# A change to a kernel

A Trainium2 kernel in raw Bass. Each change is traced through the code before it is run; then its result is given, and at the end why.

## The inputs

From the reference program:

~~~python
kernel_name = 'mk_adj_resnorm_d1_adj_r2_fb550d'
_drawn_inputs = setup_inputs
def setup_inputs(seed: int=0):
    np.random.seed(seed)
    _w = jnp.asarray
    def _rec_inputs():
        import jax
        import jax.numpy as jnp
        _gk = jax.random.key(seed)
        x = 7.22e-05 + 1 * jax.random.normal(jax.random.fold_in(_gk, 1), (2048, 512), jnp.float32)
        _w = (1.0 + jnp.arange(2048, dtype=jnp.float32)) ** (-0.5)
        _w = _w / _w.mean()
        _pij = jnp.clip(0.000976562 * _w[:, None] * _w[None, :], 0.0, 1.0)
        _a = jax.random.uniform(jax.random.fold_in(_gk, 2), (2048, 2048)) < _pij
        _a = jnp.logical_or(_a, jnp.swapaxes(_a, -1, -2))
        _a = jnp.logical_or(_a, jnp.eye(2048, dtype=bool))
        _af = _a.astype(jnp.float32)
        _d = jnp.maximum(_af.sum(-1), 1.0) ** (-0.5)
        _af = _af * _d[..., :, None] * _d[..., None, :]
        adj = _af
        return (x, adj)
    x, adj = _rec_inputs()
    def _L0_gnn_setup():
        import jax, jax.numpy as jnp
        import numpy as np
        N = 4096
        D = 512
        def adjacent_mat(adj):
            adj = adj + jnp.eye(adj.shape[0], dtype=adj.dtype)
            deg = jnp.sum(adj, axis=1)
            dinv = jnp.where(deg > 0, deg ** (-0.5), 0.0).astype(adj.dtype)
            return dinv[:, None] * adj * dinv[None, :]
        key = jax.random.key(seed)
        k1, k2 = jax.random.split(key)
        x = jax.random.normal(k1, (N, D), dtype=jnp.float32)
        Coefficient2 = 1e-08 * jnp.ones((N, N), dtype=jnp.float32)
        A = jax.random.uniform(k2, (N, N), dtype=jnp.float32)
        return {'x': x, 'Coefficient2': Coefficient2, 'A': A}
    _L0_gnn_all = _L0_gnn_setup()
    _L0_gnn_in = {k: v for k, v in _L0_gnn_all.items() if k in ()}
    del _L0_gnn_all
    return {'x': x, 'adj': adj}
def setup_inputs(seed=0):
    import zlib
    import numpy as np
    out = dict(_drawn_inputs(seed))
    spreads = {}
    factors = {}
    for name, (base, spread) in spreads.items():
        noise = np.random.default_rng([zlib.crc32(name.encode()), seed]).standard_normal(out[name].shape)
        drawn = base * np.exp(spread * noise) if base else spread * noise
        out[name] = jnp.asarray(drawn.astype(out[name].dtype))
    for name, factor in factors.items():
        out[name] = (out[name] * factor).astype(out[name].dtype)
    return out
~~~

## The kernel

This version passes the check below.

~~~python
def build(nc, x, adj, out):
    from contextlib import ExitStack
    import concourse.bass as bass
    from concourse import mybir
    F32, F32R = mybir.dt.float32, mybir.dt.float32r
    ALU = mybir.AluOpType
    ACT = mybir.ActivationFunctionType
    AXIS = mybir.AxisListType
    P = 128
    N, D = x.shape
    NB = N // P
    G = 4
    NR = NB - G
    CB = 4
    NC = NB // CB
    S = 32
    NS = P // S
    SLOTS = 6
    KEPT = 4
    F = 4
    PANEL = NB * P * F
    LOT = G * P * F
    EPS = 1e-5
    TINY = 1e-30
    REST = [3, 2, 1] + list(range(NR - 1, G - 1, -1))
    MADE = list(range(NR, NB)) + [0] + REST
    GROUPS = [3, 0, 2, 1]
    a_rows = adj.rearrange("(b p) (n c) -> b p n c", p=P, c=P)
    a_cols = adj.rearrange("(k p) (m c) -> m p k c", p=P, c=P)
    a_strips = adj.rearrange("(m q u) (g s c) -> m s q u g c", u=NS, q=S, s=NS, c=P)
    x_rows = x.rearrange("(b p) d -> b p d", p=P)
    out_rows = out.rearrange("(b p) d -> b p d", p=P)
    ctx = ExitStack()
    with ctx:
        place = [1152]
        def at(name, shape, dt, offset):
            return nc.alloc_sbuf_tensor_at(name, shape, dt, offset=offset)
        def room(size):
            offset = place[0]
            place[0] += -(-size // 32) * 32
            return offset
        def sb(name, shape, dt):
            size = F
            for n in shape[1:]:
                size *= n
            return at(name, shape, dt, room(size))
        def sem(name):
            return ctx.enter_context(nc.semaphore(name))
        u_hi = sb("u_hi", [P, NB, D], F32R)
        u_lo_at = room(NB * D * F)
        u_lo = at("u_lo", [P, NB, D], F32R, u_lo_at)
        u_x = at("u_x", [P, NB, D], F32, u_lo_at)
        store_at = room((NR - 1) * PANEL)
        store = at("store", [P, NR - 1, NB, P], F32, store_at)
        store_lo = at("store_lo", [P, NR - 1, NB, P], F32R, store_at)
        w_hi_at = room(2 * PANEL)
        w_hi = at("w_hi", [P, 2, NB, P], F32R, w_hi_at)
        early_at = place[0]
        col_slots = [sb(f"col_slot{j}", [P, NB - 2 - j, P], F32) for j in range(3)]
        c0_at = room(PANEL)
        c0 = at("c0", [P, NB, P], F32, c0_at)
        c0_lo = at("c0_lo", [P, NB, P], F32R, c0_at)
        col_acc = sb("col_acc", [P, NB - 1, P], F32)
        lots_at = room(KEPT * 2 * LOT)
        lots_s, lots_r = [[at(f"lots_{name}{j}", [P, n, 2, G, P], dt, where) for j, (n, where) in
                           enumerate(((KEPT, lots_at), (SLOTS - KEPT, w_hi_at + PANEL)))]
                          for name, dt in (("s", F32), ("r", F32R))]
        w_next = at("w_next", [P, NB, P], F32R, early_at)
        x_res = at("x_res", [P, 2, D], F32, early_at)
        y_out = at("y_out", [P, 2, D], F32, early_at + 2 * D * F)
        z3_at = early_at + PANEL
        z0_at = z3_at + 2 * CB * D * F
        z_raw_at = z0_at + 2 * CB * D * F
        z_raw = at("z_raw", [P, 2, 2, D], F32R, z_raw_at)
        assert z_raw_at + 2 * 2 * D * F <= place[0]
        def panel_at(p):
            return store_at + (p - 1) * PANEL
        z = {g: at(f"z{g}", [P, 2, CB, D], F32R, where) for g, where in
             ((3, z3_at), (0, z0_at), (2, panel_at(2)), (1, panel_at(10)))}
        strips = [at(f"strips{j}", [P, NS, NC, P], F32, panel_at(p)) for j, p in enumerate((1, 9))]
        turned = [at(f"turned{j}", [P, NB, P], F32, panel_at(p)) for j, p in enumerate((8, 7))]
        w2_lo = [at(f"w2_lo{j}", [P, NB, P], F32R, panel_at(p)) for j, p in enumerate((6, 5))]
        ident = sb("ident", [P, P], F32)
        ident2 = sb("ident2", [P, P], F32)
        ones = sb("ones", [P, 1], F32)
        mhalf = sb("mhalf", [P, 1], F32)
        part_sum = sb("part_sum", [P, NB, 5], F32)
        row_sum = sb("row_sum", [P, NB], F32)
        deg = sb("deg", [P, NB], F32)
        deg_pos = sb("deg_pos", [P, NB], F32)
        deg_safe = sb("deg_safe", [P, NB], F32)
        deg_pow = sb("deg_pow", [P, NB], F32)
        dinv = sb("dinv", [P, NB], F32)
        dinv_half = sb("dinv_half", [P, NB], F32)
        stats = sb("stats", [P, 2, 6], F32)
        mean_var = sb("mean_var", [P, 2, 2], F32)
        var_eps = sb("var_eps", [P, 2], F32)
        rstd = sb("rstd", [P, 2], F32)
        ps = ctx.enter_context(nc.psum_tensor("ps", [P, 8, CB * P], F32))
        acc_last = [ps[:, m] for m in range(G)]
        acc_first = ps[:, G]
        csum = ps[:, G + 1]
        tp = [ps[:, n].rearrange("p (b c) -> p b c", c=P) for n in (G + 2, G + 3)]
        parked = [ps[:, m].rearrange("p (b c) -> p b c", c=P) for m in range(G)]
        acc_rest = [ps[:, G + 3], csum, ps[:, G + 2], ps[:, 0]]
        acc2 = [ps[:, 1], ps[:, 2]]
        s_const = sem("constants_made")
        s_ident = sem("ident_made")
        s_in = [sem(f"step_loaded{k}") for k in range(NB)]
        s_in0 = [sem(f"step0_half_loaded{h}") for h in range(2)]
        s_x = [sem(f"x_loaded{k}") for k in range(NB)]
        s_tc = sem("cols_transposed")
        s_add = sem("row_chunk_added")
        s_c0 = sem("col0_chunk_added")
        s_d0 = sem("col0_diag_added")
        s_diag = sem("store_diag_added")
        s_diagl = sem("lot_diag_added")
        s_tm = sem("row_mirrored_in_psum")
        s_mir = sem("mirror_stored")
        s_mhi = sem("corner_hi_ready")
        s_mlo = sem("corner_lo_ready")
        s_near = sem("next_col_acc_made")
        s_ca = sem("last_col_acc_made")
        s_cb = sem("col_acc_made")
        s_ones = sem("col_sum_in_psum")
        s_rsum = sem("row_summed")
        s_deg = sem("deg_made")
        s_safe = sem("deg_safe_made")
        s_pos = sem("deg_pos_made")
        s_pow = sem("deg_pow_made")
        s_dinv = sem("dinv_made")
        s_dhalf = sem("dinv_half_made")
        s_uh = sem("u_hi_ready")
        s_ul = sem("u_lo_ready")
        s_whi = sem("lot_hi_ready")
        s_wlo = sem("lot_lo_ready")
        s_p0hi = sem("panel0_hi_ready")
        s_p0lo = sem("panel0_lo_ready")
        s_prod = sem("step_multiplied")
        s_hi = sem("rest_hi_ready")
        s_lo = sem("rest_lo_ready")
        s_mm = sem("rest_panel_done")
        s_zh = sem("z_hi_ready")
        s_zl = sem("z_lo_ready")
        s_zstrip = [sem(f"z_in_strips{j}") for j in range(2)]
        s_row2 = [sem(f"strips_loaded{j}") for j in range(2)]
        s_at = sem("strips_turned")
        s_hi2 = sem("hi2_ready")
        s_lo2 = sem("lo2_ready")
        s_mm2 = sem("panel2_done")
        s_xres = [sem(f"xres_loaded{j}") for j in range(2)]
        s_res = sem("residual_added")
        s_stat = sem("stats_made")
        s_var = sem("var_made")
        s_veps = sem("var_eps_made")
        s_rstd = sem("rstd_made")
        s_y = sem("y_normalised")
        s_out = [sem(f"out_stored{j}") for j in range(2)]
        block = ctx.enter_context(nc.Block())
        def slot_of(k):
            return KEPT + k if k < SLOTS - KEPT else k % KEPT
        def lot(k, lots, part):
            j = slot_of(k)
            return lots[0][:, j, part] if j < KEPT else lots[1][:, j - KEPT, part]
        def lot_sum(k):
            return lot(k, lots_s, 0)
        def lot_lo(k):
            return lot(k, lots_r, 0)
        def lot_hi(k):
            return lot(k, lots_r, 1)
        def row(k, b0, b1):
            if b1 == 1:
                return c0[:, 0:1]
            if b0 >= NR:
                return lot_sum(k)[:, b0 - NR:b1 - NR]
            return store[:, b0 - 1:b1 - 1, k]
        def col(k, b0, b1):
            return c0[:, b0:b1] if k == 0 else col_slots[(k - 1) % 3][:, b0 - k - 1:b1 - k - 1]
        def chunks_of(k):
            if k == 0:
                return [(0, 1), (1, 5), (5, 9), (9, NR), (NR, NB)]
            return [(b, min(b + CB, NR)) for b in range(k, NR, CB)] + [(max(k, NR), NB)]
        def chunk_at(k):
            return sum(len(chunks_of(j)) for j in range(k))
        def mirrors_of(k):
            return [(i, max(b0, k + 1), b1) for i, (b0, b1) in enumerate(chunks_of(k)) if b1 > k + 1]
        def mirror_at(k):
            return sum(len(mirrors_of(j)) for j in range(1, min(k, NR)))
        MIRRORS = mirror_at(NR)
        FIRST = chunks_of(0)[1:]
        FIRST = [(0, FIRST[0][1])] + FIRST[1:]
        def first_group(k):
            return next(n for n, (b0, b1) in enumerate(FIRST) if b0 <= k < b1)
        def near_chunk(k):
            return chunk_at(k) + next(i for i, (b0, b1) in enumerate(chunks_of(k)) if b0 <= k + 1 < b1) + 1
        def last_part(k):
            return (max(k + 2, NR), NB) if k + 2 < NB else None
        def main_part(k):
            return (k + 2, NR) if k + 2 < NR else None
        def last_parts(k):
            return sum(last_part(j) is not None for j in range(k))
        def main_parts(k):
            return sum(main_part(j) is not None for j in range(k))
        def hi_of(n):
            return w_next if n == 1 else w_hi[:, (n + 1) % 2 if n == 0 else n % 2]
        def w_hi2(j):
            return w_hi[:, 1 - j]
        def place_of(m):
            return S * (m % CB), m // CB
        def z_before(n):
            return 64 * (n // 2)
        @block.sync
        def _(sp):
            def load_first():
                h = 9
                sp.dma_start(c0[:, 1:h], a_cols[0, :, 1:h]).then_inc(s_in0[0], 16)
                sp.dma_start(c0[:, 0:1], a_rows[0, :, 0:1]).then_inc(s_in0[0], 16)
                sp.dma_start(store[:, 0:h - 1, 0], a_rows[0, :, 1:h]).then_inc(s_in0[0], 16)
                sp.dma_start(c0[:, h:NB], a_cols[0, :, h:NB]).then_inc(s_in0[1], 16)
                sp.dma_start(store[:, h - 1:NR - 1, 0], a_rows[0, :, h:NR]).then_inc(s_in0[1], 16)
                sp.dma_start(lot_sum(0), a_rows[0, :, NR:NB]).then_inc(s_in0[1], 16)
                sp.dma_start(u_x[:, 0], x_rows[0]).then_inc(s_x[0], 16)
            def load_step(k):
                if k < NR:
                    sp.dma_start(store[:, k - 1:NR - 1, k], a_rows[k, :, k:NR]).then_inc(s_in[k], 16)
                if k < NB - 1:
                    if k > 3:
                        sp.wait_ge(s_tc, chunk_at(k - 2))
                    sp.dma_start(col(k, k + 1, NB), a_cols[k, :, k + 1:NB]).then_inc(s_in[k], 16)
                if k >= SLOTS:
                    sp.wait_ge(s_prod, k - KEPT + 1)
                b = max(k, NR)
                sp.dma_start(lot_sum(k)[:, b - NR:G], a_rows[k, :, b:NB]).then_inc(s_in[k], 16)
                sp.dma_start(u_x[:, k], x_rows[k]).then_inc(s_x[k], 16)
            def z_to_strips(n):
                part, g = place_of(MADE[n])
                sp.wait_ge(s_zl, n + 1)
                for t in (0, 2, 1, 3):
                    sp.dma_start(z[g][part:part + S, :, t].bitcast(F32),
                                 z_raw[S * t:S * t + S, n % 2].bitcast(F32)).then_inc(s_zstrip[n % 2], 16)
            def load_strips(q, j):
                for s in (0, 2, 1, 3):
                    sp.dma_start(strips[j][S * s:S * s + S], a_strips[q, s]).then_inc(s_row2[j], 16)
            load_first()
            for k in range(1, NB):
                load_step(k)
            for n in range(NB):
                z_to_strips(n)
                if n == 7:
                    sp.wait_ge(s_mm, 3)
                    load_strips(0, 0)
                if n == 10:
                    sp.wait_ge(s_mm, 6)
                    load_strips(1, 1)
                if n == 12:
                    for j in range(2):
                        sp.dma_start(x_res[:, j], x_rows[j]).then_inc(s_xres[j], 16)
            def next_panel(q, j):
                sp.wait_ge(s_at, NC * (q + 1))
                load_strips(q + 2, j)
                sp.wait_ge(s_res, q + 1)
                sp.dma_start(x_res[:, j], x_rows[q + 2]).then_inc(s_xres[j], 16)
                store_out(q, j)
            def store_out(q, j):
                sp.wait_ge(s_y, q + 1)
                sp.dma_start(out_rows[q], y_out[:, j]).then_inc(s_out[j], 16)
            with sp.Fori(0, NB // 2 - 1) as i:
                for j in range(2):
                    next_panel(2 * i + j, j)
            for j in range(2):
                store_out(NB - 2 + j, j)
            for j in range(2):
                sp.wait_ge(s_out[j], 16 * (NB // 2))
        @block.gpsimd
        def _(pool):
            nc.gpsimd.memset(ones[:], 1.0).then_inc(s_const, 1)
            nc.gpsimd.memset(ident[:], 0.0).then_inc(s_const, 1)
            nc.gpsimd.memset(ident2[:], 0.0).then_inc(s_const, 1)
            nc.gpsimd.memset(mhalf[:], -0.5).then_inc(s_const, 1)
            nc.gpsimd.memset(col_acc[:], 0.0).then_inc(s_const, 1)
            pool.wait_ge(s_const, 5)
            for t, v in ((ident, 1.0), (ident2, 2.0)):
                nc.gpsimd.affine_select(out=t[:], in_=t[:], compare_op=ALU.not_equal, fill=v, base=0,
                                        pattern=[[-1, P]], channel_multiplier=1).then_inc(s_ident, 1)
            pool.wait_ge(s_ident, 2)
            def accumulate(k, b0, b1, signal):
                nc.gpsimd.tensor_tensor(col_acc[:, b0 - 1:b1 - 1], col_acc[:, b0 - 1:b1 - 1], row(k, b0, b1),
                                        ALU.add).then_inc(signal, 1)
            def invert_root(k):
                pool.wait_ge(s_safe, k + 1)
                nc.gpsimd.tensor_tensor(deg_pow[:, k:k + 1], deg_safe[:, k:k + 1], mhalf[:],
                                        ALU.pow).then_inc(s_pow, 1)
                pool.wait_ge(s_pow, k + 1)
                pool.wait_ge(s_pos, k + 1)
                nc.gpsimd.tensor_tensor(dinv[:, k:k + 1], deg_pow[:, k:k + 1], deg_pos[:, k:k + 1],
                                        ALU.mult).then_inc(s_dinv, 1)
            for k in range(NB):
                if k < NB - 1:
                    if k >= 1:
                        pool.wait_ge(s_ca, last_parts(k))
                        pool.wait_ge(s_cb, main_parts(k))
                    pool.wait_ge(s_add, near_chunk(k))
                    accumulate(k, k + 1, k + 2, s_near)
                if last_part(k):
                    pool.wait_ge(s_add, chunk_at(k + 1))
                    accumulate(k, *last_part(k), s_ca)
                invert_root(k)
                if main_part(k):
                    accumulate(k, *main_part(k), s_cb)
                if 1 <= k < NR:
                    diag = store[:, k - 1, k]
                    nc.gpsimd.tensor_tensor(diag, diag, ident2[:], ALU.add).then_inc(s_diag, 1)
            def rstd_of(q, j):
                pool.wait_ge(s_veps, q + 1)
                nc.gpsimd.tensor_tensor(rstd[:, j:j + 1], var_eps[:, j:j + 1], mhalf[:], ALU.pow).then_inc(s_rstd, 1)
            with pool.Fori(0, NB // 2) as i:
                for j in range(2):
                    rstd_of(2 * i + j, j)
        @block.tensor
        def _(pe):
            def passes(out_, hi, lo, mov_hi, mov_lo, first, last):
                nc.tensor.matmul(out_, hi, mov_hi, start=first, stop=False)
                nc.tensor.matmul(out_, hi, mov_lo, start=False, stop=False)
                return nc.tensor.matmul(out_, lo, mov_hi, start=False, stop=last)
            def first_step():
                for i, (b0, b1) in enumerate(chunks_of(0)):
                    if i in (0, 3):
                        pe.wait_ge(s_in0[i // 3], 48)
                    if i >= 2:
                        pe.wait_ge(s_add, i - 1)
                    for b in range(b0, b1):
                        if i:
                            nc.tensor.transpose(parked[i - 1][:, b - b0], row(0, b, b + 1)[:, 0], ident[:])
                    for b in range(b0, b1):
                        last = nc.tensor.transpose(tp[i % 2][:, b - b0], c0[:, b], ident[:])
                    last.then_inc(s_tc, 1)
            def transpose_cols(k, i, b0, b1):
                pe.wait_ge(s_add, chunk_at(k) + i)
                if k > NR + 1:
                    pe.wait_ge(s_mlo, k - 1 - NR)
                for b in range(b0, b1):
                    src = row(k, b, b + 1) if b == k else col(k, b, b + 1)
                    last = nc.tensor.transpose(tp[0][:, b - b0], src[:, 0], ident[:])
                last.then_inc(s_tc, 1)
            def mirror(k, n, i, b0, b1):
                pe.wait_ge(s_add, chunk_at(k) + i + 1)
                if n:
                    pe.wait_ge(s_mir, n)
                for b in range(b0, b1):
                    last = nc.tensor.transpose(tp[1][:, b - b0], row(k, b, b + 1)[:, 0], ident[:])
                last.then_inc(s_tm, 1)
            def mirror_corner(k):
                pe.wait_ge(s_diagl, k - NR + 1)
                pe.wait_ge(s_add, chunk_at(k + 2))
                for b in range(k + 1, NB):
                    last = nc.tensor.transpose(tp[0][:, b - k - 1], row(k, b, b + 1)[:, 0], ident[:])
                last.then_inc(s_tm, 1)
            def col_sums(k):
                pe.wait_ge(s_near, k)
                pe.wait_ge(s_deg, k)
                nc.tensor.matmul(csum[:, k:k + 1], col_acc[:, k - 1], ones[:], start=True, stop=True).then_inc(s_ones, 1)
            def multiply_unit(k, m):
                if m == 0:
                    pe.wait_ge(s_ul, k + 1)
                    pe.wait_ge(s_wlo, k + 1)
                    if k == 0:
                        pe.wait_ge(s_c0, len(FIRST))
                    if k > NR:
                        pe.wait_ge(s_mlo, k - NR)
                if m < G:
                    last = passes(acc_last[m], lot_hi(k)[:, m], lot_lo(k)[:, m], u_hi[:, k], u_lo[:, k],
                                  k == 0, k == NB - 1)
                else:
                    pe.wait_ge(s_p0lo, first_group(k) + 1)
                    last = passes(acc_first, w_hi[:, 0, k], c0_lo[:, k], u_hi[:, k], u_lo[:, k],
                                  k == 0, k == NB - 1)
                    last.then_inc(s_prod, 1)
            def multiply_rest(n, tiles):
                p = REST[n]
                for t in tiles:
                    if n == 0 and t == 0:
                        pe.wait_ge(s_mir, MIRRORS)
                    if t % CB == 0:
                        pe.wait_ge(s_lo, NC * n + t // CB + 1)
                    last = passes(acc_rest[n % 4], hi_of(n)[:, t], store_lo[:, p - 1, t], u_hi[:, t], u_lo[:, t],
                                  t == 0, t == NB - 1)
                if t == NB - 1:
                    last.then_inc(s_mm, 1)
            pe.wait_ge(s_ident, 2)
            first_step()
            for k in range(1, NB):
                cols_left = list(enumerate(chunks_of(k)))
                mirrors_left = [(mirror_at(k - 1) + n, m) for n, m in enumerate(mirrors_of(k - 1))] if 2 <= k <= NR else []
                units_left = list(range(G + 1)) if k >= 2 else []
                pe.wait_ge(s_in[k], 16 * ((k < NR) + (k < NB - 1) + 1))
                summed = False
                while cols_left or mirrors_left or units_left:
                    if cols_left:
                        i, (b0, b1) = cols_left.pop(0)
                        transpose_cols(k, i, b0, b1)
                    if mirrors_left:
                        n, (i, b0, b1) = mirrors_left.pop(0)
                        mirror(k - 1, n, i, b0, b1)
                    if units_left:
                        multiply_unit(k - 2, units_left.pop(0))
                    if not summed:
                        col_sums(k)
                        summed = True
                if k > NR:
                    multiply_rest(0, range(CB * (k - NR - 1), CB * (k - NR)))
                    mirror_corner(k - 1)
            for m in range(G + 1):
                multiply_unit(NB - 2, m)
            multiply_rest(0, range(CB * (NB - NR - 1), NB - 2))
            for m in range(G + 1):
                multiply_unit(NB - 1, m)
            multiply_rest(0, range(NB - 2, NB))
            for n in range(1, len(REST)):
                if n == 2:
                    pe.wait_ge(s_mlo, G - 1)
                elif n > 2:
                    pe.wait_ge(s_zl, n + 2 if n > 3 else 1)
                multiply_rest(n, range(NB))
            def multiply2(q, j, ready=lambda i: None):
                for i, g in enumerate(GROUPS):
                    ready(i)
                    pe.wait_ge(s_lo2, NC * q + i + 1)
                    for t in range(CB):
                        last = passes(acc2[j], w_hi2(j)[:, CB * g + t], w2_lo[j][:, CB * g + t],
                                      z[g][:, 0, t], z[g][:, 1, t],
                                      i == 0 and t == 0, i == NC - 1 and t == CB - 1)
                last.then_inc(s_mm2, 1)
            def z_ready(i):
                for j in range(2):
                    pe.wait_ge(s_zstrip[j], 128 * (i + 1))
            multiply2(0, 0, z_ready)
            multiply2(1, 1)
            with pe.Fori(1, NB // 2) as i:
                for j in range(2):
                    q = 2 * i + j
                    pe.wait_ge(s_res, q - 1)
                    multiply2(q, j)
        @block.scalar
        def _(act):
            def lot_high(k):
                if k < NR:
                    act.wait_ge(s_add, chunk_at(k + 1))
                else:
                    act.wait_ge(s_diagl, k - NR + 1)
                b = max(k, NR) - NR
                nc.scalar.activation(lot_hi(k)[:, b:G], lot_sum(k)[:, b:G], ACT.Copy).then_inc(s_whi, 1)
            def store_mirrors(k):
                for n, (i, b0, b1) in enumerate(mirrors_of(k)):
                    act.wait_ge(s_tm, mirror_at(k) + n + 1)
                    nc.scalar.activation(store[:, k - 1, b0:b1], tp[1][:, 0:b1 - b0], ACT.Copy).then_inc(s_mir, 1)
            def corner_high(k):
                act.wait_ge(s_tm, MIRRORS + k - NR + 1)
                act.wait_ge(s_prod, NB - KEPT)
                j = slot_of(k + 1)
                nc.scalar.activation(lots_r[0][:, j:j + NB - 1 - k, 1, k - NR], tp[0][:, 0:NB - 1 - k],
                                     ACT.Copy).then_inc(s_mhi, 1)
            def first_high(n):
                act.wait_ge(s_c0, n + 1)
                if n == 0:
                    act.wait_ge(s_d0, 1)
                b0, b1 = FIRST[n]
                nc.scalar.activation(w_hi[:, 0, b0:b1], c0[:, b0:b1], ACT.Copy).then_inc(s_p0hi, 1)
            def u_high(k):
                act.wait_ge(s_x[k], 16)
                act.wait_ge(s_dinv, k + 1)
                nc.scalar.activation(u_hi[:, k], u_x[:, k], ACT.Copy, scale=dinv[:, k:k + 1]).then_inc(s_uh, 1)
            def rest_high(n, cs=range(NC)):
                if n == 0:
                    act.wait_ge(s_prod, SLOTS - KEPT)
                elif n == 1:
                    act.wait_ge(s_tc, chunk_at(NB))
                elif n == 2:
                    act.wait_ge(s_prod, NB)
                else:
                    act.wait_ge(s_mm, n - 1 if n > 3 else 1)
                act.wait_ge(s_mir, mirror_at(REST[0] + 1) if n == 0 else MIRRORS)
                act.wait_ge(s_diag, REST[0] if n == 0 else NR - 1)
                for c in cs:
                    nc.scalar.activation(hi_of(n)[:, CB * c:CB * c + CB], store[:, REST[n] - 1, CB * c:CB * c + CB],
                                         ACT.Copy).then_inc(s_hi, 1)
            def z_high(n, src):
                m = MADE[n]
                if n >= 2:
                    act.wait_ge(s_zstrip[n % 2], z_before(n))
                nc.scalar.activation(z_raw[:, n % 2, 0], src, ACT.Copy, scale=dinv_half[:, m:m + 1]).then_inc(s_zh, 1)
            def z_rest(n):
                act.wait_ge(s_mm, n + 1)
                z_high(G + 1 + n, acc_rest[n % 4])
            for k in range(NB):
                if 1 <= k - 1 < NR:
                    store_mirrors(k - 1)
                if k >= 1:
                    u_high(k - 1)
                if k > NR:
                    corner_high(k - 1)
                lot_high(k)
                if k < len(FIRST):
                    first_high(k)
                if NR - NC <= k < NR:
                    rest_high(0, range(k - NR + NC, k - NR + NC + 1))
            u_high(NB - 1)
            rest_high(1)
            act.wait_ge(s_prod, NB)
            act.wait_ge(s_dhalf, 1)
            z_high(0, acc_last[0])
            z_high(1, acc_last[1])
            rest_high(2)
            z_high(2, acc_last[2])
            z_high(3, acc_last[3])
            z_high(4, acc_first)
            z_rest(0)
            rest_high(3)
            z_rest(1)
            for n in range(2, len(REST) - 2):
                z_rest(n)
                rest_high(n + 2)
            def high2(q, j):
                act.wait_ge(s_mm2, q - 1)
                high2_chunks(q, j)
            def high2_chunks(q, j):
                for i, g in enumerate(GROUPS):
                    act.wait_ge(s_at, NC * q + i + 1)
                    nc.scalar.activation(w_hi2(j)[:, CB * g:CB * g + CB], turned[j][:, CB * g:CB * g + CB],
                                         ACT.Copy).then_inc(s_hi2, 1)
            z_rest(len(REST) - 2)
            high2_chunks(0, 0)
            z_rest(len(REST) - 1)
            high2_chunks(1, 1)
            with act.Fori(1, NB // 2) as i:
                for j in range(2):
                    high2(2 * i + j, j)
        @block.vector
        def _(dve):
            def add_chunk(k, i, b0, b1):
                dve.wait_ge(s_tc, chunk_at(k) + i + 1)
                w = row(k, b0, b1)
                bank = tp[i % 2 if k == 0 else 0]
                nc.vector.scalar_tensor_tensor(w, bank[:, 0:b1 - b0], 1.0, w, ALU.mult, ALU.add,
                                               accum_out=part_sum[:, k, i:i + 1]).then_inc(s_add, 1)
            def degrees(k):
                n = len(chunks_of(k))
                dve.wait_ge(s_add, chunk_at(k + 1))
                if n > 1:
                    nc.vector.tensor_reduce(row_sum[:, k:k + 1], part_sum[:, k, 0:n], AXIS.X, ALU.add).then_inc(s_rsum, 1)
                else:
                    nc.vector.tensor_scalar(row_sum[:, k:k + 1], part_sum[:, k, 0:1], 1.0, None, ALU.mult).then_inc(s_rsum, 1)
                dve.wait_ge(s_rsum, k + 1)
                if k == 0:
                    nc.vector.tensor_scalar(deg[:, 0:1], row_sum[:, 0:1], 0.5, None, ALU.mult).then_inc(s_deg, 1)
                else:
                    dve.wait_ge(s_ones, k)
                    nc.vector.tensor_scalar(deg[:, k:k + 1], csum[:, k:k + 1], row_sum[:, k:k + 1], 0.5, ALU.add,
                                            ALU.mult).then_inc(s_deg, 1)
                dve.wait_ge(s_deg, k + 1)
                nc.vector.tensor_scalar(deg_safe[:, k:k + 1], deg[:, k:k + 1], 1.0, TINY, ALU.add,
                                        ALU.max).then_inc(s_safe, 1)
                nc.vector.tensor_scalar(deg_pos[:, k:k + 1], deg[:, k:k + 1], -1.0, None, ALU.is_gt).then_inc(s_pos, 1)
            def add_col0(n):
                b0, b1 = chunks_of(0)[n + 1]
                nc.vector.tensor_tensor(c0[:, b0:b1], parked[n][:, 0:b1 - b0], c0[:, b0:b1], ALU.add).then_inc(s_c0, 1)
            def first_low(n):
                dve.wait_ge(s_p0hi, n + 1)
                b0, b1 = FIRST[n]
                nc.vector.tensor_tensor(c0_lo[:, b0:b1], c0[:, b0:b1], w_hi[:, 0, b0:b1], ALU.subtract).then_inc(s_p0lo, 1)
            def lot_low(k):
                dve.wait_ge(s_whi, k + 1)
                dve.wait_ge(s_ca, last_parts(k + 1))
                dve.wait_ge(s_near, min(k + 1, NB - 1))
                if 1 <= k < NR:
                    dve.wait_ge(s_tm, mirror_at(k + 1))
                elif NR <= k < NB - 1:
                    dve.wait_ge(s_tm, MIRRORS + k - NR + 1)
                b = max(k, NR) - NR
                nc.vector.tensor_tensor(lot_lo(k)[:, b:G], lot_sum(k)[:, b:G], lot_hi(k)[:, b:G],
                                        ALU.subtract).then_inc(s_wlo, 1)
            def corner_low(k):
                dve.wait_ge(s_mhi, k - NR + 1)
                j = slot_of(k + 1)
                slots = slice(j, j + NB - 1 - k)
                nc.vector.tensor_tensor(lots_r[0][:, slots, 0, k - NR], tp[0][:, 0:NB - 1 - k],
                                        lots_r[0][:, slots, 1, k - NR], ALU.subtract).then_inc(s_mlo, 1)
            def u_low(k):
                dve.wait_ge(s_uh, k + 1)
                nc.vector.scalar_tensor_tensor(u_lo[:, k], u_x[:, k], dinv[:, k:k + 1], u_hi[:, k],
                                               ALU.mult, ALU.subtract).then_inc(s_ul, 1)
            def rest_low(n, cs=range(NC)):
                dve.wait_ge(s_cb, main_parts(REST[0] if n == 0 else NB))
                dve.wait_ge(s_near, REST[0] if n == 0 else NB - 1)
                for c in cs:
                    dve.wait_ge(s_hi, NC * n + c + 1)
                    tiles = slice(CB * c, CB * c + CB)
                    nc.vector.tensor_tensor(store_lo[:, REST[n] - 1, tiles], store[:, REST[n] - 1, tiles],
                                            hi_of(n)[:, tiles], ALU.subtract).then_inc(s_lo, 1)
            def z_low(n, src):
                m = MADE[n]
                dve.wait_ge(s_zh, n + 1)
                nc.vector.scalar_tensor_tensor(z_raw[:, n % 2, 1], src, dinv_half[:, m:m + 1], z_raw[:, n % 2, 0],
                                               ALU.mult, ALU.subtract).then_inc(s_zl, 1)
            dve.wait_ge(s_ident, 2)
            for k in range(NB):
                for i, (b0, b1) in enumerate(chunks_of(k)):
                    add_chunk(k, i, b0, b1)
                degrees(k)
                if k == 0:
                    nc.vector.tensor_tensor(c0[:, 0], c0[:, 0], ident2[:], ALU.add).then_inc(s_d0, 1)
                    for n in range(len(FIRST)):
                        add_col0(n)
                if k >= NR:
                    diag = lot_sum(k)[:, k - NR]
                    nc.vector.tensor_tensor(diag, diag, ident2[:], ALU.add).then_inc(s_diagl, 1)
                if k > NR:
                    corner_low(k - 1)
                if k >= 1:
                    lot_low(k - 1)
                    u_low(k - 1)
                    if k - 1 < len(FIRST):
                        first_low(k - 1)
                if NR - NC <= k < NR:
                    rest_low(0, range(k - NR + NC, k - NR + NC + 1))
            lot_low(NB - 1)
            u_low(NB - 1)
            nc.vector.tensor_scalar(dinv_half[:], dinv[:], 0.5, None, ALU.mult).then_inc(s_dhalf, 1)
            rest_low(1)
            z_low(0, acc_last[0])
            z_low(1, acc_last[1])
            rest_low(2)
            z_low(2, acc_last[2])
            z_low(3, acc_last[3])
            z_low(4, acc_first)
            def z_rest(n):
                z_low(G + 1 + n, acc_rest[n % 4])
            def turn(q, i, j):
                g = GROUPS[i]
                nc.vector.transpose(turned[j][:, CB * g:CB * g + CB].rearrange("p t (q u) -> p u t q", u=NS),
                                    strips[j][:, :, g].rearrange("p u (t b) -> p u t b", b=S)).then_inc(s_at, 1)
            def low2(q, i, j):
                dve.wait_ge(s_hi2, NC * q + i + 1)
                tiles = slice(CB * GROUPS[i], CB * GROUPS[i] + CB)
                nc.vector.tensor_tensor(w2_lo[j][:, tiles], turned[j][:, tiles], w_hi2(j)[:, tiles],
                                        ALU.subtract).then_inc(s_lo2, 1)
            z_rest(0)
            rest_low(3)
            z_rest(1)
            for n in range(2, len(REST) - 2):
                z_rest(n)
                rest_low(n + 2)
                if n >= len(REST) - 4:
                    q = n - (len(REST) - 4)
                    dve.wait_ge(s_row2[q], 64)
                    dve.wait_ge(s_mm, n + 1)
                    for i in range(NC):
                        turn(q, i, q)
            z_rest(len(REST) - 2)
            for i in range(NC):
                low2(0, i, 0)
            z_rest(len(REST) - 1)
            for i in range(NC):
                low2(1, i, 1)
            def panel2(q, i, j):
                dve.wait_ge(s_row2[j], 64 * i + 64)
                dve.wait_ge(s_lo2, NC * (q - 1))
                turn(q, 0, j)
                dve.wait_ge(s_mm2, q - 1)
                for c in range(1, NC):
                    turn(q, c, j)
                    low2(q, c - 1, j)
                low2(q, NC - 1, j)
            def finish(q, i, j, again):
                dve.wait_ge(s_xres[j], 16 * i + 16)
                if again:
                    dve.wait_ge(s_out[j], 16 * i)
                dve.wait_ge(s_mm2, q + 1)
                nc.vector.tensor_tensor(y_out[:, j], acc2[j], x_res[:, j], ALU.add).then_inc(s_res, 1)
                dve.wait_ge(s_res, q + 1)
                nc.vector.bn_stats(stats[:, j], y_out[:, j]).then_inc(s_stat, 1)
                dve.wait_ge(s_ident, 2)
                dve.wait_ge(s_stat, q + 1)
                nc.vector.bn_aggr(mean_var[:, j], stats[:, j]).then_inc(s_var, 1)
                dve.wait_ge(s_var, q + 1)
                nc.vector.tensor_scalar(var_eps[:, j:j + 1], mean_var[:, j, 1:2], EPS, None,
                                        ALU.add).then_inc(s_veps, 1)
                dve.wait_ge(s_rstd, q + 1)
                nc.vector.tensor_scalar(y_out[:, j], y_out[:, j], mean_var[:, j, 0:1], rstd[:, j:j + 1],
                                        ALU.subtract, ALU.mult).then_inc(s_y, 1)
            finish(0, 0, 0, False)
            panel2(2, 1, 0)
            finish(1, 0, 1, False)
            with dve.Fori(1, NB // 2 - 1) as i:
                for j in range(2):
                    q = 2 * i + j
                    panel2(q + 1, i + j, 1 - j)
                    finish(q, i, j, True)
            panel2(NB - 1, NB // 2 - 1, 1)
            finish(NB - 2, NB // 2 - 1, 0, True)
            finish(NB - 1, NB // 2 - 1, 1, True)
def kernel(x, adj):
    import numpy as np
    import concourse.bacc as bacc
    from concourse import mybir
    from concourse.bass_utils import run_bass_kernel_spmd
    nc = bacc.Bacc("TRN2", target_bir_lowering=False, num_devices=1, dynamic_dma_scratch_size=1024)
    arrays = {"x": np.ascontiguousarray(x), "adj": np.ascontiguousarray(adj)}
    aps = [nc.dram_tensor(n, a.shape, mybir.dt.float32, kind="ExternalInput").ap() for n, a in arrays.items()]
    out = nc.dram_tensor("out", arrays["x"].shape, mybir.dt.float32, kind="ExternalOutput").ap()
    build(nc, *aps, out)
    return run_bass_kernel_spmd(nc, [arrays], core_ids=[0]).results[0]["out"]
~~~

## The check

Each version is built for the chip and then run in the instruction-level simulator with its race detector on. The run must end, and the outputs must be finite and agree with the reference within bounds. A version can fail by a data race, a semaphore race, a deadlock, NaN or inf, wrong values, a read of memory that it has not written, or a refusal by the build. The simulator fills memory that was never written with NaN and refuses most reads of bytes that still belong to an earlier tile. The race detector takes semaphore waits and drains, with what follows from them, as order. Queue order serves between TensorE's matmuls and transposes, except in the row-tile case below; on another engine it does not order a compute instruction's write after an earlier compute instruction's read, whatever the distance. It also counts as data races, when nothing orders them, two engines on one PSUM bank and 32-partition quadrant, reads included; two matmuls from different row tiles of one tiling mode into one bank and quadrant; and two Pool instructions in which different Q7 cores both read or both write the same 16 partitions, the cores being counted from each operand's start partition. A wait on an engine's compute instruction covers its earlier compute instructions. Most reads of SBUF or PSUM bytes last written under another tensor's name are refused, padding included.

## Change 1, to the kernel above

~~~diff
--- before.py
+++ after.py
@@ -183,7 +183,8 @@
         def chunk_at(k):
             return sum(len(chunks_of(j)) for j in range(k))
         def mirrors_of(k):
-            return [(i, max(b0, k + 1), b1) for i, (b0, b1) in enumerate(chunks_of(k)) if b1 > k + 1]
+            parts = [(i, max(b0, k + 1), b1) for i, (b0, b1) in enumerate(chunks_of(k)) if b1 > k + 1]
+            return parts[-1:] + parts[:-1]
         def mirror_at(k):
             return sum(len(mirrors_of(j)) for j in range(1, min(k, NR)))
         MIRRORS = mirror_at(NR)
@@ -201,6 +202,12 @@
             return sum(last_part(j) is not None for j in range(k))
         def main_parts(k):
             return sum(main_part(j) is not None for j in range(k))
+        def done_by(k):
+            if k < 2 or k >= NR:
+                return (G + 1) * max(k, 0)
+            return (G + 1) * k - 3
+        def bank_of(k, i):
+            return i % 2 if k < 2 else 0
         def hi_of(n):
             return w_next if n == 1 else w_hi[:, (n + 1) % 2 if n == 0 else n % 2]
         def w_hi2(j):
@@ -301,10 +308,9 @@
                         pool.wait_ge(s_cb, main_parts(k))
                     pool.wait_ge(s_add, near_chunk(k))
                     accumulate(k, k + 1, k + 2, s_near)
+                invert_root(k)
                 if last_part(k):
-                    pool.wait_ge(s_add, chunk_at(k + 1))
                     accumulate(k, *last_part(k), s_ca)
-                invert_root(k)
                 if main_part(k):
                     accumulate(k, *main_part(k), s_cb)
                 if 1 <= k < NR:
@@ -335,12 +341,12 @@
                         last = nc.tensor.transpose(tp[i % 2][:, b - b0], c0[:, b], ident[:])
                     last.then_inc(s_tc, 1)
             def transpose_cols(k, i, b0, b1):
-                pe.wait_ge(s_add, chunk_at(k) + i)
+                pe.wait_ge(s_add, chunk_at(k) + i - (k == 1 and i > 0))
                 if k > NR + 1:
                     pe.wait_ge(s_mlo, k - 1 - NR)
                 for b in range(b0, b1):
                     src = row(k, b, b + 1) if b == k else col(k, b, b + 1)
-                    last = nc.tensor.transpose(tp[0][:, b - b0], src[:, 0], ident[:])
+                    last = nc.tensor.transpose(tp[bank_of(k, i)][:, b - b0], src[:, 0], ident[:])
                 last.then_inc(s_tc, 1)
             def mirror(k, n, i, b0, b1):
                 pe.wait_ge(s_add, chunk_at(k) + i + 1)
@@ -388,12 +394,13 @@
                     last.then_inc(s_mm, 1)
             pe.wait_ge(s_ident, 2)
             first_step()
+            units = [(j, m) for j in range(NB) for m in range(G + 1)]
             for k in range(1, NB):
                 cols_left = list(enumerate(chunks_of(k)))
                 mirrors_left = [(mirror_at(k - 1) + n, m) for n, m in enumerate(mirrors_of(k - 1))] if 2 <= k <= NR else []
-                units_left = list(range(G + 1)) if k >= 2 else []
+                units_left = units[done_by(k - 1):done_by(k)]
                 pe.wait_ge(s_in[k], 16 * ((k < NR) + (k < NB - 1) + 1))
-                summed = False
+                first = True
                 while cols_left or mirrors_left or units_left:
                     if cols_left:
                         i, (b0, b1) = cols_left.pop(0)
@@ -401,20 +408,19 @@
                     if mirrors_left:
                         n, (i, b0, b1) = mirrors_left.pop(0)
                         mirror(k - 1, n, i, b0, b1)
-                    if units_left:
-                        multiply_unit(k - 2, units_left.pop(0))
-                    if not summed:
+                    if units_left and (units_left[0][0] < k - 1 or k > NR or not cols_left and not mirrors_left):
+                        multiply_unit(*units_left.pop(0))
+                    if first:
                         col_sums(k)
-                        summed = True
+                        if k > NR:
+                            mirror_corner(k - 1)
+                        first = False
                 if k > NR:
                     multiply_rest(0, range(CB * (k - NR - 1), CB * (k - NR)))
-                    mirror_corner(k - 1)
-            for m in range(G + 1):
-                multiply_unit(NB - 2, m)
-            multiply_rest(0, range(CB * (NB - NR - 1), NB - 2))
-            for m in range(G + 1):
-                multiply_unit(NB - 1, m)
-            multiply_rest(0, range(NB - 2, NB))
+            multiply_rest(0, range(CB * (NB - NR - 1), NB - 1))
+            for unit in units[done_by(NB - 1):]:
+                multiply_unit(*unit)
+            multiply_rest(0, range(NB - 1, NB))
             for n in range(1, len(REST)):
                 if n == 2:
                     pe.wait_ge(s_mlo, G - 1)
@@ -449,8 +455,8 @@
                     act.wait_ge(s_diagl, k - NR + 1)
                 b = max(k, NR) - NR
                 nc.scalar.activation(lot_hi(k)[:, b:G], lot_sum(k)[:, b:G], ACT.Copy).then_inc(s_whi, 1)
-            def store_mirrors(k):
-                for n, (i, b0, b1) in enumerate(mirrors_of(k)):
+            def store_mirrors(k, n0, n1):
+                for n, (i, b0, b1) in list(enumerate(mirrors_of(k)))[n0:n1]:
                     act.wait_ge(s_tm, mirror_at(k) + n + 1)
                     nc.scalar.activation(store[:, k - 1, b0:b1], tp[1][:, 0:b1 - b0], ACT.Copy).then_inc(s_mir, 1)
             def corner_high(k):
@@ -493,17 +499,20 @@
                 z_high(G + 1 + n, acc_rest[n % 4])
             for k in range(NB):
                 if 1 <= k - 1 < NR:
-                    store_mirrors(k - 1)
-                if k >= 1:
+                    store_mirrors(k - 1, 0, 1)
+                if 1 <= k <= NR:
                     u_high(k - 1)
+                if 1 <= k - 1 < NR:
+                    store_mirrors(k - 1, 1, NC)
                 if k > NR:
                     corner_high(k - 1)
                 lot_high(k)
+                if k >= NR:
+                    u_high(k)
                 if k < len(FIRST):
                     first_high(k)
                 if NR - NC <= k < NR:
                     rest_high(0, range(k - NR + NC, k - NR + NC + 1))
-            u_high(NB - 1)
             rest_high(1)
             act.wait_ge(s_prod, NB)
             act.wait_ge(s_dhalf, 1)
@@ -539,7 +548,7 @@
             def add_chunk(k, i, b0, b1):
                 dve.wait_ge(s_tc, chunk_at(k) + i + 1)
                 w = row(k, b0, b1)
-                bank = tp[i % 2 if k == 0 else 0]
+                bank = tp[bank_of(k, i)]
                 nc.vector.scalar_tensor_tensor(w, bank[:, 0:b1 - b0], 1.0, w, ALU.mult, ALU.add,
                                                accum_out=part_sum[:, k, i:i + 1]).then_inc(s_add, 1)
             def degrees(k):
@@ -572,7 +581,7 @@
                 dve.wait_ge(s_ca, last_parts(k + 1))
                 dve.wait_ge(s_near, min(k + 1, NB - 1))
                 if 1 <= k < NR:
-                    dve.wait_ge(s_tm, mirror_at(k + 1))
+                    dve.wait_ge(s_tm, mirror_at(k) + 1)
                 elif NR <= k < NB - 1:
                     dve.wait_ge(s_tm, MIRRORS + k - NR + 1)
                 b = max(k, NR) - NR
@@ -603,8 +612,13 @@
                                                ALU.mult, ALU.subtract).then_inc(s_zl, 1)
             dve.wait_ge(s_ident, 2)
             for k in range(NB):
+                n = len(chunks_of(k))
                 for i, (b0, b1) in enumerate(chunks_of(k)):
                     add_chunk(k, i, b0, b1)
+                    if 1 <= k < NR and i == min(1, n - 2):
+                        lot_low(k - 1)
+                    if 1 <= k < NR and i == min(2, n - 2):
+                        u_low(k - 1)
                 degrees(k)
                 if k == 0:
                     nc.vector.tensor_tensor(c0[:, 0], c0[:, 0], ident2[:], ALU.add).then_inc(s_d0, 1)
@@ -615,15 +629,17 @@
                     nc.vector.tensor_tensor(diag, diag, ident2[:], ALU.add).then_inc(s_diagl, 1)
                 if k > NR:
                     corner_low(k - 1)
-                if k >= 1:
+                if k >= NR:
                     lot_low(k - 1)
+                if k == NR:
                     u_low(k - 1)
-                    if k - 1 < len(FIRST):
-                        first_low(k - 1)
+                if k >= NR:
+                    u_low(k)
+                if 1 <= k <= len(FIRST):
+                    first_low(k - 1)
                 if NR - NC <= k < NR:
                     rest_low(0, range(k - NR + NC, k - NR + NC + 1))
             lot_low(NB - 1)
-            u_low(NB - 1)
             nc.vector.tensor_scalar(dinv_half[:], dinv[:], 0.5, None, ALU.mult).then_inc(s_dhalf, 1)
             rest_low(1)
             z_low(0, acc_last[0])
~~~

### Trace

1. The diff, in order.
 - `mirrors_of(k)`: the last part (lot columns 12..15) comes first. This alters the order on `tp[1]`, `s_tm` and `s_mir`.
 - `done_by`, `bank_of`: new Python helpers.
 - Pool: `invert_root(k)` moves before the last part, and `wait_ge(s_add, chunk_at(k + 1))` is removed.
 - `transpose_cols`: row 1 alternates `tp[0]`/`tp[1]`, with its `s_add` wait one lower for i>0.
 - PE loop: units come from a flat list, `col_sums` and `mirror_corner` run in the first trip after the unit, and the tail is reordered.
 - Scalar: `store_mirrors` is split and `u_high` moved, with `u_high(k)` in step k from 12 on.
 - Vector: `bank_of`; `lot_low(k-1)` and `u_low(k-1)` move between the chunks for k<12; `lot_low` waits for the first mirror only; from 12 on, `lot_low(k-1)` and `u_low(k)` follow `degrees(k)`.

2. Numbers. NB=16, NR=12, G=4. Chunks per row: 5 for row 0; 4 for rows 1-3; 3 for 4-7; 2 for 8-11; 1 for 12-15. `chunk_at(1)=5`, `chunk_at(2)=9`. A mirror list such as that of k=1 becomes (3,12,16),(0,2,5),(1,5,9),(2,9,12). The counts do not change, so `mirror_at` is unaffected.

3. Does Pool read row k's lot before Vector adds it? The removed wait was `s_add >= chunk_at(k+1)`. `invert_root(k)` now precedes the read and waits `s_safe >= k+1`. Vector issues that instruction after its own `wait_ge(s_add, chunk_at(k + 1))` in `degrees(k)`. The order holds.

4. Are row 1's banks safe? i=0 waits s_add 5, and i=1 waits 5 as well: all reads of both banks by row 0 are done. i=2 waits 6, so chunk 0 has left `tp[0]`; i=3 waits 7, so chunk 1 has left `tp[1]`. Vector reads the same `bank_of(k, i)`. In step 2, mirror (3,12,16) of row 1 waits `s_add >= 5+3+1 = 9` before writing `tp[1]`. No PSUM conflict appears.

5. May `lot_low(k-1)` overwrite the lot after only one mirror? `lot_lo` shares bytes with `lot_sum`. The only mirror that reads the lot is the part (12,16), now first, and `mirror_at(k) + 1` inside `lot_low(k)` covers it. The others read `store`. Pool's reads are covered by `s_ca` and `s_near`, and Scalar's by `s_whi`. That is sufficient.

6. PE units for the first trips. `done_by`: 0, 5, 7, 12, ..., `done_by(11)=52`, `done_by(12)=60`, 65, 70, 75.
 - Step 1 takes units[0:5], row 0, held back until `cols_left` is empty. `multiply_unit(0,0)` needs `s_ul` 1 and `s_wlo` 1. Vector issues `lot_low(0)` after chunk 1 and `u_low(0)` after chunk 2 of row 1. `s_c0 >= 4` covers the parked banks that the start=True products overwrite. m=4 needs `s_p0lo` 1 from `first_low(0)`, after `degrees(1)`, whose `s_ones` 1 comes from `col_sums(1)` in trip one. It proceeds.
 - Step 2 takes (1,0),(1,1), held until columns and mirrors are empty. The first trip issues column chunk 0 and the first mirror, which is what `lot_low(1)` needs.

7. A middle trip, step 8: units (6,2),(6,3),(6,4),(7,0),(7,1). The three of row 6 satisfy `6 < 7` and have no m==0 waits. Row 8 has two chunks, so `lot_low(7)` and `u_low(7)` follow chunk 0 and precede `degrees(8)`. (7,0) is reached after both chunks are transposed, and its inputs do not depend on a later PE instruction. SP's reuse wait for `load_step(8)`, `s_prod >= 5`, needs unit 4, complete in step 6. No cycle.

8. Step 12: units[52:60] = (10,2..4),(11,0..4). The first trip issues `transpose_cols(12)`, the one mirror of row 11, (10,2), then `col_sums(12)`. Vector passes `degrees(12)` and then issues `lot_low(11)`, `u_low(11)` and `u_low(12)`. Scalar gives `u_high(11)`, `lot_high(12)` (after `s_diagl` 1) and `u_high(12)` (after `s_dinv` 13 from Pool). All can run.

9. Count of `s_wlo` at that point: `lot_low(0..10)` in steps 1..11, once each, as `min(1, n-2)` is a valid i, and `lot_low(11)` in step 12. The total is 12.

10. Step 13 on PE. units[60:65] = (12,0)..(12,4). The first trip runs `transpose_cols(13,0)`, with no mirrors. Is unit (12,0) held back until `col_sums(13)` has gone out? The condition is `units_left[0][0] < k - 1 or k > NR or ...`; 12 < 12 is false, but 13 > 12 is true. So `multiply_unit(12, 0)` comes first, with `pe.wait_ge(s_wlo, k + 1)`, that is 13. Only afterwards comes `if first: col_sums(k)`, then `mirror_corner(k - 1)`.

11. Who raises `s_wlo` to 13? Only `lot_low(12)`. On Vector it stands in step 13 under `if k >= NR: lot_low(k-1)`, after `degrees(13)`. `degrees(13)` executes `dve.wait_ge(s_ones, 13)`. The 13th increment of `s_ones` comes from `col_sums(13)`, queued on PE behind the wait of step 10. Vector waits for PE and PE for Vector.

12. Is there a second edge? `lot_low(12)` itself waits `s_tm >= MIRRORS + 1`, raised by `mirror_corner(12)`, also behind the blocked unit. Even without `degrees`, the cycle would stand. In the former code step 13 handled row 11's unit, whose `lot_low(11)` came earlier in Vector's program. The stationary waits belong to PE's own instruction stream, and the Trainium skill's TensorE page allows only LDWEIGHTS to be pulled ahead, with MATMULs in program order; `col_sums` cannot overtake.

13. Remaining places. `corner_high(12)` and `u_high(13)` on Scalar lie past the stall. The new tail of PE is never reached. Vector's in-place `u_low` reads `u_x` after `s_uh`, so the earlier moves leave no unordered pair.

14. Weighing: steps 0 to 12 appear ordered, with no race found. The cycle in step 13 depends on no timing: PE holds at `s_wlo` 12 of 13 while Vector holds at `s_ones` 12 of 13. The forecast is a deadlock, certain on every schedule.

Verdict before the run: it deadlocks (chance of passing: 2 in 100).

### Result

The version deadlocked.

~~~text
DeadlockException: Deadlock detected!
simulate(): machine quiescent with 17 timeline(s) still parked — deadlock:
  Core 0: PE waits for DVE, DVE waits for PE.
  The program has branches, so an instruction said to be still to come may never run.
  Core 0: PE is stuck at I-1187 (Matmult, kernel.py:328): lot_lo_ready (Sem160) is 12 and must be >= 13. DVE I-2795 (TensorTensor, kernel.py:588) would add
~~~

## Trying a fix

Steps 10 to 12 found it: PE's `lot_lo_ready` at 12 of 13 is `multiply_unit(12, 0)`, ahead of `col_sums(13)` and `mirror_corner(12)`, both needed by `lot_low(12)`. Steps 14 and 15 repeat the order. The repair must issue both before the first trip's unit.

~~~diff
--- before.py
+++ after.py
@@ -409,6 +409,4 @@
                         n, (i, b0, b1) = mirrors_left.pop(0)
                         mirror(k - 1, n, i, b0, b1)
-                    if units_left and (units_left[0][0] < k - 1 or k > NR or not cols_left and not mirrors_left):
-                        multiply_unit(*units_left.pop(0))
                     if first:
                         col_sums(k)
@@ -416,4 +414,6 @@
                             mirror_corner(k - 1)
                         first = False
+                    if units_left and (units_left[0][0] < k - 1 or k > NR or not cols_left and not mirrors_left):
+                        multiply_unit(*units_left.pop(0))
                 if k > NR:
                     multiply_rest(0, range(CB * (k - NR - 1), CB * (k - NR)))
~~~

In step 13, `col_sums(13)` releases `degrees(13)`, and `mirror_corner(12)` releases `corner_high(12)`, whose `s_prod` 12 was met in step 12. Then `corner_low(12)` can run, and `lot_low(12)` behind it raises `s_wlo` to 13. Steps 14 and 15 follow the same chain. No count or address changes, and `s_mlo` still guards `tp[0]`. In earlier steps `col_sums` needs no unit from its own trip. The remaining risk is a hidden race in the moved Vector work or the new tail. Chance of passing: 88 in 100.

The patched version passed the check.

The pass confirms that all three increments of `s_wlo` in steps 13 to 15, and the last one after the loop, can be reached, and that the reordered tail runs to the end; the patched version was not run on a chip. It cures the fault without a new wait. It gives up a little freedom in steps 3 to 12, where the first trip's unit now queues behind the waits of `col_sums(k)`, although the cycle lay only where `k > NR`.

## Why change 1 failed

The deciding rule comes from the code: in one engine's stream a wait must not precede the instruction on which its increment depends.

Before the change the loop was protected by its distance. Step k multiplied row k - 2, whose `lot_low` Vector had issued in step k - 1, so the unit could stand ahead of `col_sums(k)`.

The Trainium skill's TensorE page keeps MATMULs in program order, so a chip should hang as well (not run).

The trace in hindsight. Steps 10 and 11 decided it. Step 9's total of 12 agrees with the message. Step 6 errs on what `lot_low(1)` needs: on Vector it follows chunk 1 of row 2, whose transposes PE issues in the second trip, not the first. No cycle follows from that, because PE issues (1,0) and (1,1) only after all chunks and mirrors of that step. Step 12's second edge, through `s_tm`, is real in the code, though the printed message shows only the `s_wlo` wait; the patched version removes both edges with the same move.

The stop in step 13 bears out that steps 0 to 12 can proceed. Step 13 of the trace left the new tail of PE unexamined because the failing version never reached it; the patched version ran those lines without a reported fault.

To carry over. When a software pipeline on one engine is made one step shorter, list for each unit moved the semaphore counts it needs. Check that every instruction of the same engine on which those increments depend, here the column sum and the corner transpose, is issued before it, especially in the steps after the schedule changes form.
